# A change to a kernel

A Trainium2 kernel in raw Bass. Each change is traced through the code before it is run; then its result is given, and at the end why.

## The inputs

From the reference program:

~~~python
kernel_name = 'mk_early_fusion_d1_tok_img768_r4_2cabc1'
~~~

The reference program's inputs, by name, type and shape:

~~~text
x: float32 [8, 3, 96, 96]
txt: float32 [8, 512, 192]
L0_tok_W: float32 [192, 768]
L0_tok_b: float32 [192]
L0_attn_Wq: float32 [192, 192]
L0_attn_Wk: float32 [192, 192]
L0_attn_Wv: float32 [192, 192]
L0_attn_Wo: float32 [192, 192]
L0_attn_gammas: float32 [3]
L0_attn_gn_weight: float32 [192]
L0_attn_gn_bias: float32 [192]
L0_ffn_router_w: float32 [16, 192]
L0_ffn_w1: float32 [192, 3072]
L0_ffn_w2: float32 [3072, 192]
~~~

## The kernel

This version passes the check below. Parts that the changes do not touch are left out, as marked.

~~~python
import math
from contextlib import ExitStack
import concourse.bass as bass
from concourse import mybir
F32 = mybir.dt.float32
F32R = mybir.dt.float32r
ALU = mybir.AluOpType
ACT = mybir.ActivationFunctionType
AX = mybir.AxisListType
P = 128
B = 8
D = 192
# ... lines 13 to 15 left out
NT = -(-L // P)
LAST = L - (NT - 1) * P
HALF = L // 2
H = 3
# ... lines 20 to 32 left out
NW = len(TILE_E)
# ... lines 34 to 37 left out
W2_PARTS = NW // W2_PART
TOKENS = B * L
# ... lines 40 to 43 left out
SEG = 4
U_BANK = 3
QK_W, V_W, O_W, R_W = 512, 256, D, E
AW = QK_W + V_W + O_W + R_W
DECAY_L = 127 + L + 1
def rows(I):
    return P if I < NT - 1 else LAST
def width(t):
    return WIDTHS[t]
def down_banks(t):
    return 4 if t % 2 else 6
# ... lines 55 to 61 stand in the diff
    two_banks, third = SCORE_BANKS[hh]
    if I in (2, 3):
        return 512 * third + (I - 2) * (L - 2 * P)
    return 512 * two_banks + {0: 0, 1: L, 4: L + L - P}[I]
def nth(b, per, k):
    return b * per + k
def early_fusion(nc, patches, txt, tok_w, tok_b, gammas, gn_w, gn_b, attn_w, w1, w2, out):
# ... lines 69 to 72 left out
    def sem(name):
        return ctx.enter_context(nc.semaphore(name))
    with ctx:
        def overlay(first, later):
            made = []
            for group in (first, later):
# ... lines 79 to 91 left out
        res = [res0, res1, res2]
# ... lines 93 to 118 left out
        decay, xn, xa_hi, xa_lo, xb, q01_hi, q01_lo, k01_hi, k01_lo, q2, k2_hi, k2_lo, sc0, sc1, pr1 = both[0]
# ... lines 120 to 135 left out
        xn2 = sb("xn2", [P, SEG, 256])
# ... lines 137 to 139 left out
        rstd = sb("rstd", [P, NT])
        st6b, mvb, vepsb, rstdb = sb("st6b", [P, SEG, 6]), sb("mvb", [P, SEG, 2]), sb("vepsb", [P, SEG]), sb("rstdb", [P, SEG])
        nmr, nmrb = sb("nmr", [P, NT]), sb("nmrb", [P, SEG])
# ... lines 143 to 153 left out
        lsum = sb("lsum", [P, SEG, E])
        lmax, lsub, lexp = sb("lmax", [P, SEG]), sb("lsub", [P, SEG, E]), sb("lexp", [P, SEG, E])
        top, left = sb("top", [P, SEG, TOPK]), sb("left", [P, SEG, E])
        chosen, tsum, tinv, comb = sb("chosen", [P, SEG, E]), sb("tsum", [P, SEG]), sb("tinv", [P, SEG]), sb("comb", [P, SEG, E])
        decay_rows = nc.dram_tensor("decay_rows", [H, P * DECAY_L], F32).ap()
        comb_dram = nc.dram_tensor("comb_dram", [E, TOKENS], F32).ap()
        h_dram = nc.dram_tensor("h_dram", [TOKENS, D], F32).ap()
        out_rows = out.rearrange("b l d -> (b l) d")
        ld_aw, ld_pat, ld_gam, ld_gn = sem("ld_aw"), [sem("ld_pat0"), sem("ld_pat1")], sem("ld_gam"), sem("ld_gn")
        ld_h0, ld_h = sem("ld_h0"), sem("ld_h")
        consts = sem("consts")
# ... lines 165 to 171 stand in the diff
        v_done, v_copied = sem("v_done"), sem("v_copied")
        s_done, decayed, nm_ready = sem("s_done"), sem("decayed"), sem("nm_ready")
        exp_done, den_ready, probs_ready = sem("exp_done"), sem("den_ready"), sem("probs_ready")
        probs_scaled = sem("probs_scaled")
        pt_done, pt_copied = sem("pt_done"), sem("pt_copied")
        o_done, o_copied = sem("o_done"), sem("o_copied")
        gn_part, gn_sum, gn_var = sem("gn_part"), sem("gn_sum"), sem("gn_var")
        y_coeff, y_hi, y_lo = sem("y_coeff"), sem("y_hi"), sem("y_lo")
        wo_done, wo_added, ln2_var, xn2_ready = sem("wo_done"), sem("wo_added"), sem("ln2_var"), sem("xn2_ready")
        first_normed = sem("first_normed")
        x2t_done, x2_hi, x2_lo = sem("x2t_done"), sem("x2_hi"), sem("x2_lo")
        lg_done, l_sub, l_exp = sem("lg_done"), sem("l_sub"), sem("l_exp")
        comb_ready, ct_done, ct_copied, ct_stored = sem("comb_ready"), sem("ct_done"), sem("ct_copied"), sem("ct_stored")
        tick = {n: sem(f"tick_{n}") for n in ("dve", "pool", "pe")}
        ld_w1, ld_w2, w1_split = sem("ld_w1"), [sem("ld_w2_0"), sem("ld_w2_1")], sem("w1_split")
        rw_ready, w2_split = sem("rw_ready"), sem("w2_split")
        ld_gate = [sem(f"ld_gate{i}") for i in range(4)]
        up_done, gelu_done, gated, act_hi_ready, act_lo_ready = sem("up_done"), sem("gelu_done"), sem("gated"), sem("act_hi_ready"), sem("act_lo_ready")
        down_done, acc_a_copied, acc_r_copied = sem("down_done"), sem("acc_a_copied"), sem("acc_r_copied")
        outt_done, out_ready = sem("outt_done"), sem("out_ready")
        out_stored = [sem(f"out_stored{i}") for i in range(3)]
        h_stored, ld_res = sem("h_stored"), [sem(f"ld_res{i}") for i in range(3)]
        block = ctx.enter_context(nc.Block())
        def apart(eng, name):
            eng.sem_inc(tick[name], 1)
        def iterations(eng, body):
            body(0, tail=False, later=False, more=True, ahead=True)
            body(1, tail=True, later=False, more=True, ahead=True)
            with eng.Fori(2, B - 2) as b:
                body(b, tail=True, later=True, more=True, ahead=True)
            body(B - 2, tail=True, later=True, more=True, ahead=False)
            body(B - 1, tail=True, later=True, more=False, ahead=False)
        LB = B - 1
        STEPS = NTT * NW
        def tokens(ap, b, I):
            return ap[:rows(I), bass.ds(b, 1), I, :].rearrange("p a d -> p (a d)")
        @block.sync
        def _(sp):
            def load_h(b0, b1, s):
                src = txt[b0:b1]
                sp.dma_start(h[IMG:P, b0:b1, 0, :], src[:, 0:P - IMG, :].rearrange("b p d -> p b d")).then_inc(s, 16)
                for I in range(1, NT - 1):
                    lo = I * P - IMG
                    sp.dma_start(h[:, b0:b1, I, :], src[:, lo:lo + P, :].rearrange("b p d -> p b d")).then_inc(s, 16)
                sp.dma_start(h[0:LAST, b0:b1, NT - 1, :], src[:, TXT - LAST:TXT, :].rearrange("b p d -> p b d")).then_inc(s, 16)
            sp.dma_start(gam[:, :], gammas.partition_broadcast(P)).then_inc(ld_gam, 16)
            for i in range(2):
                part = slice(i * KT // 2, (i + 1) * KT // 2)
                sp.dma_start(pat[:, part, :], patches[:, part, :]).then_inc(ld_pat[i], 16)
                sp.dma_start(tokw[:, part, :], tok_w[:, part, :]).then_inc(ld_pat[i], 16)
            sp.dma_start(tokb[:, :], tok_b).then_inc(ld_pat[1], 16)
            load_h(0, 1, ld_h0)
            sp.dma_start(aw_raw[:, :, :], attn_w).then_inc(ld_aw, 16)
            load_h(1, B, ld_h)
            sp.dma_start(w1_raw, w1[:, :, 0:W1_SHARE]).then_inc(ld_w1, 16)
            sp.dma_start(gnw[:, :], gn_w).then_inc(ld_gn, 16)
            sp.dma_start(gnb[:, :], gn_b).then_inc(ld_gn, 16)
            sp.wait_ge(decay_built, 1)
            sp.dma_start(decay_rows.rearrange("h (p l) -> p h l", l=DECAY_L), drow[:, :, :]).then_inc(decay_stored, 16)
            sp.wait_ge(decay_stored, 16)
            shifted = decay_rows[:, 127:127 + P * (DECAY_L - 1)].rearrange("h (p l) -> p h l", l=DECAY_L - 1)
            sp.dma_start(decay[:, :, :], shifted[:, :, 0:L]).then_inc(ld_decay, 16)
            def store_ct(t):
                n = width(t)
                sp.wait_ge(ct_copied, t + 1)
                sp.dma_start(comb_dram[:, FROM[t]:FROM[t] + n], ct[:, 0:n]).then_inc(ct_stored, 16)
            def store_h(u):
                sp.wait_ge(wo_added, nth(u, 3, 3))
                dst = h_dram[bass.ds(u * L, L), :]
                src = h[:, bass.ds(u, 1), :, :].rearrange("p a t d -> p (a t) d")
                sp.dma_start(dst[0:(NT - 1) * P, :].rearrange("(t p) d -> p t d", p=P), src[:, 0:NT - 1, :]).then_inc(h_stored, 16)
                sp.dma_start(dst[(NT - 1) * P:L, :], src[0:LAST, NT - 1, :]).then_inc(h_stored, 16)
            def by_segment(ap, t):
                return ap[FROM[t]:FROM[t] + width(t), :].rearrange("(g p) d -> p g d", g=SEG)
            def load_res(t):
                if t >= 3:
                    sp.wait_ge(out_stored[t % 3], 16 * (t // 3))
                r = width(t) // SEG
                sp.dma_start(res[t % 3][:r, :, :], by_segment(h_dram, t)).then_inc(ld_res[t % 3], 16)
            def load_w2(p):
                if p >= 2:
                    sp.wait_ge(w2_split, p - 1)
                sp.dma_start(w2_raw[p % 2], w2[:, p * W2_PART:(p + 1) * W2_PART, :]).then_inc(ld_w2[p % 2], 16)
            def body(b, tail, later, more, ahead):
                if not more:
                    sp.wait_ge(h_stored, 32 * (B - 3))
                    for t in range(3):
                        load_res(t)
                sp.wait_ge(w1_split, nth(b, 1, 1))
                if more:
                    sp.dma_start(w1_raw, w1[:, :, bass.ds((b + 1) * W1_SHARE, W1_SHARE)]).then_inc(ld_w1, 16)
                else:
                    load_w2(0)
                    load_w2(1)
                if later:
                    store_h(b - 2)
            iterations(sp, body)
            def gates(t, first, end):
                n = width(t)
                for e in range(first, end):
                    last = LAST_OF[(e - 4) % E] + 1
                    if e >= 4:
                        sp.wait_ge(gated, nth(t, NW, last))
                    elif t:
                        sp.wait_ge(gated, nth(t - 1, NW, last))
                    src = comb_dram[e, FROM[t]:FROM[t] + n].partition_broadcast(P)
                    sp.dma_start(gate[e % 4][:, 0:n], src).then_inc(ld_gate[e % 4], 16)
            def store_out(t):
                sp.wait_ge(out_ready, t + 1)
                r = width(t) // SEG
                sp.dma_start(by_segment(out_rows, t), res[t % 3][:r, :, :]).then_inc(out_stored[t % 3], 16)
            store_ct(0)
            sp.wait_ge(ct_stored, 16)
# ... lines 285 to 287 left out
            store_h(LB - 1)
# ... lines 289 to 301 left out
            sp.wait_ge(h_stored, 32 * B)
            for t in range(1, NTT):
                sp.wait_ge(ct_stored, 16 * (t + 1))
# ... lines 305 to 314 left out
            for i in range(3):
                sp.wait_ge(out_stored[i], 16 * (NTT // 3))
        @block.gpsimd
        def _(pool):
            pool.memset(ident[:, :], 0.0)
            pool.drain()
# ... lines 321 to 327 left out
            pool.drain()
# ... lines 329 to 335 left out
            pool.drain()
            pool.memset(head_mean[0:HD, 0:HD], 1.0 / HD)
            pool.memset(head_mean[HD:P, HD:P], 1.0 / HD)
            pool.drain()
            def rstd_of(b, var_sem, rs, m2, ve, nmean, ready, n=NT):
# ... lines 341 to 343 left out
                pool.drain()
                pool.tensor_tensor(nmean[:, :], nmean[:, :], rs[:, :], ALU.mult).then_inc(ready, 1)
            def twice(normed, n, dst, ready):
# ... lines 347 to 352 stand in the diff
                if isinstance(b, int) and b == 0:
                    pool.wait_ge(aw_lo_ready, 1)
# ... lines 355 to 359 left out
                pool.drain()
# ... lines 361 to 363 left out
            rstd_of(0, ln1_var, rstd, mv, veps, nmr, ln1_rstd)
            pool.wait_ge(ld_gn, 32)
            def gn_coefficients(t):
                pool.wait_ge(gn_var, nth(t, 1, 1))
                pool.tensor_tensor(grstd[:, :], gvar[:, :], neg_half[:, 0:2], ALU.pow)
                pool.drain()
                pool.tensor_tensor(gscale[:, :], grstd[:, :], gnw[:, :], ALU.mult)
                pool.drain()
                pool.tensor_tensor(gsub[:, :], gtot[:, :, 0], gscale[:, :], ALU.mult)
                pool.drain()
                pool.tensor_tensor(gshift[:, :], gnb[:, :], gsub[:, :], ALU.subtract).then_inc(y_coeff, 1)
# ... lines 375 to 381 stand in the diff
                if p == 0:
                    pool.wait_ge(exp_done, nth(LB, H, H))
                pool.tensor_copy(w2_hi[:, part, :], raw[:, :, 0:P])
                pool.tensor_copy(w2_r[:, part, :], raw[:, :, P:256])
                pool.drain()
                pool.tensor_tensor(w2_lo[:, part, :], raw[:, :, 0:P], w2_hi[:, part, :], ALU.subtract)
                pool.tensor_tensor(w2_r[:, part, HD:P], raw[:, :, P + HD:256], w2_r[:, part, HD:P],
                                   ALU.subtract).then_inc(w2_split, 1)
            def body(b, tail, later, more, ahead):
                if not more:
                    second_rstd(0)
# ... lines 393 to 412 stand in the diff
        @block.scalar
        def _(sc_eng):
# ... lines 415 to 420 left out
            a.activation(emb[:, 0, :], ps[:, 0, 0:B * IMG], ACT.Identity, bias=tokb[:, 0:1])
            a.activation(emb[0:HD, 1, :], ps[0:HD, 1, 0:B * IMG], ACT.Identity, bias=tokb[0:HD, 1:2]).then_inc(emb_copied, 1)
# ... lines 423 to 427 left out
            def second_norm(t, segs=range(SEG)):
                r = width(t) // SEG
                if 0 in segs:
                    a.wait_ge(ln2_rstd, t + 1)
                for g in segs:
                    last = a.activation(xn2[:r, g, 0:D], res[t % 3][:r, g, :], ACT.Identity, bias=nmrb[:r, g:g + 1],
                                        scale=rstdb[:r, g:g + 1])
                if SEG - 1 in segs:
                    last.then_inc(ln2_normed, 1)
            def norm_apply(b, rs, nmean, rs_ready, dst, normed, tiles=range(NT)):
                a.wait_ge(rs_ready, nth(b, 1, 1))
                for I in tiles:
                    r = rows(I)
                    last = a.activation(dst[:r, I, 0:D], tokens(h, b, I), ACT.Identity, bias=nmean[:r, I:I + 1],
                                        scale=rs[:r, I:I + 1])
                last.then_inc(normed, 1)
# ... lines 444 to 462 left out
            def v_copy(b, parts):
                for i, (bank, t0, n) in enumerate(((6, 0, 2), (7, 2, 2), (3, 4, 1))):
# ... lines 465 to 470 left out
                    copy(v[:r, t0:t0 + n, P + HD:3 * P], src[:, :, HD:256]).then_inc(v_copied, 1)
            def exps(b, hh, tiles=range(NT)):
                s = hh % 2
                if hh == 0 and not (isinstance(b, int) and b == 0):
                    a.wait_ge(pt_done, nth(b - 1, 4 * H, 4 * H))
                for I in tiles:
                    if I == 0:
                        a.wait_ge(nm_ready, nth(b, 2 * H, 2 * hh + 1))
                    elif I == 1:
                        a.wait_ge(nm_ready, nth(b, 2 * H, 2 * hh + 2))
# ... lines 481 to 487 left out
            def pt_copy(b, hh, groups=(0, 1, 2, 3), banks=None):
                for g in groups:
                    bank = (banks or PT_BANKS[hh])[g]
                    a.wait_ge(pt_done, nth(b, 4 * H, 4 * hh + g + 1))
                    if g == 0:
                        last = copy(pt[:KEY_LAST, 0, :], ps[:KEY_LAST, bank, :])
                    elif g == 1:
                        copy(pt[:KEY_LAST, 1, 0:LAST], ps[:KEY_LAST, bank, 0:LAST])
                        last = copy(pt[:, 1, 64:64 + 3 * P], ps[:, bank, P:4 * P])
                    elif g == 2:
                        last = copy(pt[:, 2, :], ps[:, bank, :])
                    else:
                        last = copy(pt[:, 3, 0:3 * P], ps[:, bank, 0:3 * P])
                    last.then_inc(pt_copied, 1)
# ... lines 502 to 516 left out
            def x2_round(t, c, bank=U_BANK):
                n = width(t)
                a.wait_ge(x2t_done, nth(t, 2, c + 1))
                copy(x2[t % 2][:, 2 * c, 0:n], ps[:, bank, 0:n]).then_inc(x2_hi, 1)
            def logits_exp(t):
                r = width(t) // SEG
                a.wait_ge(l_sub, t + 1)
                a.activation(lexp[:r, :, :], lsub[:r, :, :], ACT.Exp).then_inc(l_exp, 1)
            def comb_copy(t, bank=U_BANK):
                n = width(t)
# ... lines 527 to 530 left out
            def body(b, tail, later, more, ahead):
                t = b - 1
                qk_round(b, (0,))
                if tail:
# ... lines 535 to 544 stand in the diff
                exps(b, 1, (0,))
                if tail:
                    o_copy(t, 1, 2)
                if not more:
# ... lines 549 to 551 left out
                v_copy(b, (0,))
                exps(b, 1, (2,))
                v_copy(b, (1,))
# ... lines 555 to 563 stand in the diff
                    y_whole(t, 0)
                pt_copy(b, 1, (0, 1))
                if tail:
                    y_round(t, 1)
                pt_copy(b, 1, (2, 3))
                if not more:
# ... lines 570 to 574 left out
                if more:
                    x_hi(b + 1, 0)
                    x_hi(b + 1, 1)
                exps(b, 2, (1, 2, 3, 4))
            norm_apply(0, rstd, nmr, ln1_rstd, xn, first_normed, range(DVE_TILES, NT))
            x_hi(0, 0)
            x_hi(0, 1)
            round_router()
            iterations(a, body)
            def gelu(j):
                n = width(j // NW)
                a.wait_ge(up_done, j + 1)
                if j >= 3:
                    a.wait_ge(act_lo_ready, j - 2)
                a.activation(act[j % 3][:, 0:n], ps[:, up_bank(j), 0:n], ACT.Gelu_apprx_tanh).then_inc(gelu_done, 1)
            def act_round(j):
                n = width(j // NW)
# ... lines 592 to 595 left out
            def acc_copy(t):
                n = width(t)
# ... lines 598 to 600 left out
                else:
                    a.wait_ge(y_lo, nth(LB, 2, 2))
                copy(out_a[:, 0:n], ps[:, down_banks(t), 0:n]).then_inc(acc_a_copied, 1)
            def beside_first(k):
                if k == 0:
                    pt_copy(LB, 2, (0, 1), LAST_PT)
                elif k == 1:
                    pt_copy(LB, 2, (2, 3), LAST_PT)
                elif k == 3:
                    o_copy(LB, 1, 2)
                elif k == 7:
                    y_round(LB, 0)
                    y_whole(LB, 0)
# ... lines 614 to 623 stand in the diff
                elif k == 15:
                    logits_exp(1)
                elif k == 18:
                    comb_copy(1)
            def beside(t, k):
# ... lines 629 to 632 left out
                if k == 3:
                    second_norm(t + 1, (0, 1))
                elif k == 4:
                    second_norm(t + 1, (2, 3))
# ... lines 637 to 656 left out
        def _(dve):
            dve.memset(drow[:, :, :], 0.0)
            dve.drain()
# ... lines 660 to 664 left out
            while n < L - 1:
                m = min(n, L - 1 - n)
                dve.drain()
# ... lines 668 to 676 left out
            def norm_stats(b, s6, m2, ve, signal):
                norm_parts(b, s6)
                dve.drain()
# ... lines 680 to 683 left out
            def norm_join(s6, m2, ve, signal):
                for I in range(NT):
                    dve.bn_aggr(m2[:rows(I), I, :], s6[:rows(I), I, :])
                dve.drain()
                dve.tensor_scalar(ve[:, :], m2[:, :, 1], EPS, None, ALU.add).then_inc(signal, 1)
# ... lines 689 to 704 left out
            dve.drain()
            norm_parts(0, st6, (0,))
            dve.drain()
# ... lines 708 to 725 left out
            def x_ext(b):
                for i, bank in enumerate((0, 2)):
                    dve.wait_ge(xt_done, nth(b, 2, i + 1))
                    dve.tensor_reduce(ps[:, bank + 1, SUMS:KEY_LAST],
                                      ps[:, bank, :].rearrange("p (t n) -> p t n", n=P), AX.X, ALU.add).then_inc(xt_ext, 1)
# ... lines 731 to 737 left out
            def qk_rest(b, tiles):
                for i, (dst, hi, bank) in enumerate(((q01_lo, q01_hi, 6), (q2, q2, 0), (k01_lo, k01_hi, 4), (k2_lo, k2_hi, 0))):
                    if i not in tiles:
                        continue
                    p0 = HD if dst is q2 else 0
                    dve.wait_ge(qk_hi, nth(b, 4, i + 1))
                    sub(two(dst[p0:P, :]), halves(bank, p0), two(hi[p0:P, :])).then_inc(qk_lo, 1)
            def apply_decay(b, hh):
                s = hh % 2
                for I in range(NT):
# ... lines 748 to 756 left out
                    if I in (0, NT - 1):
                        dve.drain()
                        cols = slice(0, 1) if I == 0 else slice(1, NT)
                        dve.tensor_scalar(nm[s][:, cols], mx[s][:, cols], -1.0, None, ALU.mult).then_inc(nm_ready, 1)
            def normalise(b, hh):
                s = hh % 2
                dve.wait_ge(exp_done, nth(b, H, hh + 1))
                dve.tensor_tensor(den[s][:, :], zero_score[s][:, :], lower_count[:, :], ALU.mult)
                dve.drain()
                dve.tensor_tensor(den[s][:, :], den[s][:, :], row_sum[s][:, :], ALU.add)
                dve.drain()
                last = dve.reciprocal(inv_den[s][:, :], den[s][:, :])
                if hh == 2:
                    last.then_inc(den_ready, 1)
                dve.drain()
                for I in range(2 if hh == 2 else 0, NT):
                    t = pr[s][:rows(I), OFF[I]:OFF[I] + WIDTH[I]]
                    last = dve.tensor_scalar(t, t, inv_den[s][:rows(I), I:I + 1], None, ALU.mult)
                last.then_inc(probs_ready, 1)
            def gn_stats(t, i):
                dve.wait_ge(o_copied, nth(t, 2, i + 1))
                for j in range(2):
                    dve.bn_stats(gst[:, i, 6 * j:6 * j + 6], ot[:, i, j * HALF:(j + 1) * HALF])
            def gn_partial(t):
                gn_stats(t, 1)
                dve.drain()
                for i in range(2):
                    dve.bn_aggr(gmv[:, i, :], gst[:, i, :])
                dve.drain()
# ... lines 786 to 792 stand in the diff
                dve.tensor_tensor(gtmp[:, :], gtot[:, :, 0], gtot[:, :, 0], ALU.mult)
                dve.drain()
                dve.tensor_tensor(gvar[:, :], gtot[:, :, 1], gtmp[:, :], ALU.subtract)
                dve.drain()
                dve.tensor_scalar(gvar[:, :], gvar[:, :], 0.0, EPS, ALU.max, ALU.add).then_inc(gn_var, 1)
# ... lines 798 to 802 left out
            def add_attention(t, banks, parts=(0, 1, 2)):
                for i in parts:
# ... lines 805 to 808 left out
                    src = ps[:r, bank, 0:256 * n].rearrange("p (t d) -> p t d", t=n)[:, :, 0:D]
                    dve.tensor_tensor(dst, src, dst, ALU.add).then_inc(wo_added, 1)
                dve.drain()
# ... lines 812 to 819 stand in the diff
                for g in range(SEG):
                    dve.bn_aggr(mvb[:r, g, :], st6b[:r, g, :])
                dve.drain()
                dve.tensor_scalar(vepsb[:r, :], mvb[:r, :, 1], EPS, None, ALU.add).then_inc(ln2_var, 1)
            def x2_rest(t, c, bank=U_BANK):
                n, dst = width(t), x2[t % 2]
# ... lines 826 to 830 left out
            def wide(ap, n):
                return ap.unsqueeze(2).broadcast_to([ap.shape[0], SEG, n])
            def router_shift(t, bank=U_BANK):
                r = width(t) // SEG
                dve.wait_ge(lg_done, t + 1)
                parts = ps[:r, bank, 0:SEG * 2 * E].rearrange("p (g i e) -> p g e i", g=SEG, i=2)
                dve.tensor_reduce(lsum[:r, :, :], parts, AX.X, ALU.add)
                dve.drain()
                dve.tensor_reduce(lmax[:r, :], lsum[:r, :, :], AX.X, ALU.max)
                dve.drain()
                dve.tensor_tensor(lsub[:r, :, :], lsum[:r, :, :], wide(lmax[:r, :], E), ALU.subtract).then_inc(l_sub, 1)
# ... lines 842 to 847 left out
            def router_left(t):
                r = width(t) // SEG
                dve.drain()
                for g in range(SEG):
                    dve.match_replace(left[:r, g, :], top[:r, g, :], lexp[:r, g, :], -1.0)
                dve.tensor_reduce(tsum[:r, :], top[:r, :, :], AX.X, ALU.add)
            def router_weights(t):
                r = width(t) // SEG
                dve.drain()
                dve.reciprocal(tinv[:r, :], tsum[:r, :])
                dve.tensor_scalar(left[:r, :, :], left[:r, :, :], 0.0, None, ALU.is_lt)
                dve.drain()
                dve.tensor_tensor(chosen[:r, :, :], left[:r, :, :], lexp[:r, :, :], ALU.mult)
                dve.drain()
                dve.tensor_tensor(comb[:r, :, :], chosen[:r, :, :], wide(tinv[:r, :], E), ALU.mult).then_inc(comb_ready, 1)
            def body(b, tail, later, more, ahead):
# ... lines 864 to 866 left out
                qk_rest(b, (0, 1, 2))
                if tail:
# ... lines 869 to 877 stand in the diff
                apply_decay(b, 0)
                apply_decay(b, 1)
                if not more:
                    x2_rest(0, 0, 4)
                    x2_rest(0, 1, 5)
# ... lines 883 to 893 stand in the diff
                apply_decay(b, 2)
                if tail:
                    y_rest(t, (0,))
                if ahead:
                    dve.wait_ge(ln1_rstd, nth(b, 1, 2))
                    norm_stats(b + 2, st6, mv, veps, ln1_var)
                if tail:
                    y_rest(t, (1,))
                if more:
# ... lines 903 to 906 left out
                    x_lo(b + 1, (1,))
                    if tail:
# ... lines 909 to 914 stand in the diff
            iterations(dve, body)
            def weigh(j):
                t, e = j // NW, TILE_E[j % NW]
                n = width(t)
                dve.wait_ge(gelu_done, j + 1)
                dve.wait_ge(ld_gate[e % 4], 16 * (t * (E // 4) + e // 4 + 1))
                dve.tensor_tensor(act[j % 3][:, 0:n], act[j % 3][:, 0:n], gate[e % 4][:, 0:n], ALU.mult).then_inc(gated, 1)
            def act_rest(j):
                n = width(j // NW)
                dve.wait_ge(act_hi_ready, j + 1)
                sub(act_lo[j % 3][:, 0:n], act[j % 3][:, 0:n], act_hi[j % 3][:, 0:n]).then_inc(act_lo_ready, 1)
            def acc_copy(t):
                n = width(t)
# ... lines 928 to 931 left out
            def add_out(t):
                r, bank = width(t) // SEG, down_banks(t)
                hb = res[t % 3]
                main = ps[:r, bank, :].rearrange("p (g d) -> p g d", g=SEG)
                rest = ps[:r, bank + 1, :].rearrange("p (g d) -> p g d", g=SEG)
                dve.wait_ge(outt_done, t + 1)
                dve.tensor_tensor(out_t[:r, :, :], rest[:, :, HD:P], hb[:r, :, P:D], ALU.add)
                dve.tensor_tensor(hb[:r, :, 0:P], main, hb[:r, :, 0:P], ALU.add)
# ... lines 940 to 949 stand in the diff
                elif k == 8:
                    y_rest(LB)
                elif k == 10:
                    add_attention(LB, (4, 5, 2))
# ... lines 954 to 957 left out
                elif k == 14:
                    router_shift(1)
# ... lines 960 to 998 left out
        def _(pe):
# ... lines 1000 to 1023 left out
            def x_transpose(b):
                if isinstance(b, int) and b == 0:
                    pe.wait_ge(first_normed, 2)
                else:
                    pe.wait_ge(xn_ready, nth(b - 1, 1, 1))
                    pe.wait_ge(decayed, nth(b - 1, NT * H, NT * H))
                for c in range(2):
# ... lines 1031 to 1033 left out
                    last.then_inc(xt_done, 1)
# ... lines 1035 to 1053 left out
            def values(b, tail):
                ah, al, bh, bl = weights(QK_W, QK_W + V_W)
                for I in range(NT):
                    if I == 0:
                        pe.wait_ge(decayed, nth(b, NT * H, NT))
                    if I == 2:
                        pe.wait_ge(decayed, nth(b, NT * H, 2 * NT))
# ... lines 1061 to 1067 left out
                    if I in (1, 3, 4):
                        last.then_inc(v_done, 1)
            def score_parts(hh, I):
# ... lines 1071 to 1080 stand in the diff
                            for hh, (dst, m0, m1) in enumerate(both):
                                g = slice(HD * hh, HD * hh + HD)
                                last = mm(dst, a_[g, q], b_[g, m0:m1], i == 0, i == len(passes) - 1)
                    if I in (4, 3):
                        last.then_inc(s_done, 1)
            def scores_third(b, more):
                if not more:
                    pe.wait_ge(x2_lo, nth(0, 2, 2))
                for I in TILE_ORDER:
                    q = slice(I * P, I * P + rows(I))
                    for dst, m0, m1 in score_parts(2, I):
# ... lines 1092 to 1100 stand in the diff
                ah, al, bh, bl = weights(QK_W + V_W, QK_W + V_W + O_W)
                pe.wait_ge(y_lo, nth(t, 2, 1))
                for I in range(NT):
                    r = rows(I)
# ... lines 1105 to 1107 left out
                    for i, (y, w) in enumerate(passes):
                        if I == 0 and i == 3:
                            pe.wait_ge(y_lo, nth(t, 2, 2))
                        last = mm(ps[:r, bank, at:at + D], y[:, c], w, i == 0, i == len(passes) - 1)
                    if I in (1, 3, 4):
                        last.then_inc(wo_done, 1)
            def probs_transpose(b, hh, groups=(0, 1, 2, 3), banks=None):
                s = hh % 2
                def tile(bank, at, I, J):
                    n, src = (P if J < NT - 1 else KEY_LAST), OFF[I] + (J - I) * P
                    return pe.transpose(ps[:n, bank, at:at + P], pr[s][:, src:src + n], ident[:, :])
                for g in groups:
                    bank = (banks or PT_BANKS[hh])[g]
                    if g == 0:
                        pe.wait_ge(probs_ready, nth(b, H, hh + 1))
                        if hh == 2:
                            pe.wait_ge(probs_scaled, nth(b, 1, 1))
                        for I in range(NT - 1):
                            last = tile(bank, I * P, I, NT - 1)
                    elif g == 1:
                        tile(bank, 0, NT - 1, NT - 1)
                        for I in range(3):
                            last = tile(bank, (I + 1) * P, I, 2)
                    elif g == 2:
                        for I in range(4):
                            last = tile(bank, I * P, I, 3)
                    else:
                        for I in range(2):
                            tile(bank, I * P, I, 1)
                        last = tile(bank, 2 * P, 0, 0)
                    last.then_inc(pt_done, 1)
            def attend(b, hh, main=6):
# ... lines 1140 to 1142 left out
                pe.wait_ge(pt_copied, nth(b, 4 * H, 4 * hh + 2))
# ... lines 1144 to 1146 left out
                pe.wait_ge(pt_copied, nth(b, 4 * H, 4 * hh + 3))
                mm(ps[:, main, :], v[:, 3, cols], pt[:, 2, :], False, False)
                pe.wait_ge(pt_copied, nth(b, 4 * H, 4 * hh + 4))
# ... lines 1150 to 1153 left out
            def x2_transpose(t, c, bank=U_BANK):
                r = width(t) // SEG
                if c == 0:
                    pe.wait_ge(xn2_ready, t + 1)
                    apart(pe, "pe")
                    if t >= 2:
                        pe.wait_ge(ct_copied, t)
                    elif t == 1:
                        pe.wait_ge(o_copied, nth(LB, 2, 2))
                elif bank == U_BANK:
                    pe.wait_ge(x2_lo, nth(t, 2, 1))
                for g in range(SEG):
                    last = pe.transpose(ps[:, bank, g * r:(g + 1) * r], xn2[:r, g, c * P:(c + 1) * P], ident[:r, :r])
                last.then_inc(x2t_done, 1)
            def logits(t, bank=U_BANK):
# ... lines 1169 to 1175 stand in the diff
                    x = [x2[t % 2][:, i, c] for i in range(3)]
                    near, rest = [rw[:, i, :, :].rearrange("p i e -> p (i e)") for i in range(2)]
                    last = series(ps[:r, bank, 2 * E * g:2 * E * (g + 1)], [(x[0], near), (x[1], near), (x[2], rest)])
                last.then_inc(lg_done, 1)
            def comb_transpose(t, bank=U_BANK):
                r = width(t) // SEG
                pe.wait_ge(comb_ready, t + 1)
                for g in range(SEG):
                    last = pe.transpose(ps[0:E, bank, g * r:(g + 1) * r], comb[:r, g, :], ident[:r, :r])
                last.then_inc(ct_done, 1)
            def body(b, tail, later, more, ahead):
# ... lines 1187 to 1200 stand in the diff
                    x2_transpose(0, 0, 4)
                    x2_transpose(0, 1, 5)
                values(b, tail)
                scores_third(b, more)
                probs_transpose(b, 0, (0, 1))
                pe.wait_ge(v_copied, nth(b, 3, 3))
# ... lines 1207 to 1223 stand in the diff
                    pe.wait_ge(decayed, nth(b, NT * H, 2 * NT + 1))
                    comb_transpose(0, 4)
                attend(b, 1)
                if more:
                    x_transpose(b + 1)
                if tail and more:
                    pe.wait_ge(o_copied, nth(b, 2, 1))
                    project(t, (6, 4, 5))
            x_transpose(0)
            iterations(pe, body)
            def up(j):
                t, k = divmod(j, NW)
                n = width(t)
                if j == 0:
                    pe.wait_ge(w1_split, B)
                if j in (NW, NW + 1) or 2 <= j < NW:
                    pe.wait_ge(gelu_done, j - 1)
                elif j == NW + 2:
                    pe.wait_ge(wo_added, nth(LB, 3, 3))
# ... lines 1243 to 1251 left out
            def down(j):
# ... lines 1253 to 1257 left out
                if j == 0:
                    pe.wait_ge(o_copied, nth(LB, 2, 1))
                if j == NW:
                    pe.wait_ge(wo_added, nth(LB, 3, 3))
# ... lines 1262 to 1278 left out
            def beside_first(k):
                if k == 0:
                    pe.wait_ge(wo_added, nth(LB - 1, 3, 3))
                    pe.wait_ge(ct_copied, 1)
                    probs_transpose(LB, 2, (0, 1), LAST_PT)
                elif k == 1:
                    pe.wait_ge(pt_copied, nth(LB, 4 * H, 2 * 4 + 2))
# ... lines 1286 to 1290 left out
                elif k == 9:
                    pe.wait_ge(o_copied, nth(LB, 2, 2))
                    project(LB, (4, 5, 2))
                elif k == 12:
                    x2_transpose(1, 0)
                    pe.wait_ge(wo_added, nth(LB, 3, 3))
# ... lines 1297 to 1314 left out
            project(LB - 1, (5, 2, 3))
# ... lines 1316 to 1328 left out
                if j >= NW:
                    beside(*divmod(j, NW))
# ... lines 1331 to 1336 stand in the diff
           L0_attn_gn_weight, L0_attn_gn_bias, L0_ffn_router_w, L0_ffn_w1, L0_ffn_w2):
    import concourse.bacc as bacc
# ... lines 1339 to 1341 left out
    img = f(x).reshape(B, 3, 6, 16, 6, 16).transpose(1, 3, 5, 0, 2, 4).reshape(KT, P, B * IMG)
# ... lines 1343 to 1345 left out
    w2 = f(L0_ffn_w2).reshape(NW, P, D).transpose(1, 0, 2)
    def columns(vec):
        return np.stack([vec[0:128], np.concatenate([vec[128:192], vec[128:192]])], axis=1)
    arrays = {
        "patches": img.transpose(1, 0, 2),
        "txt": f(txt),
        "tok_w": f(L0_tok_W).T.reshape(KT, P, D).transpose(1, 0, 2),
# ... lines 1353 to 1367 left out
~~~

## The check

Each version is built for the chip and then run in the instruction-level simulator with its race detector on. The run must end, and the outputs must be finite and agree with the reference within bounds. A version can fail by a data race, a semaphore race, a deadlock, NaN or inf, wrong values, a read of memory that it has not written, or a refusal by the build. The simulator fills memory that was never written with NaN and refuses most reads of bytes that still belong to an earlier tile.

## Change 1, to the kernel above

~~~diff
--- before.py
+++ after.py
@@ -55,7 +55,7 @@
 def up_bank(j):
     return j % 2 if j < NW else j % 3
 SCORE_BANKS = [(4, 6), (0, 7), (4, 2)]
-PT_BANKS = [(0, 1, 3, 0), (0, 1, 3, 0), (2, 3, 2, 3)]
+PT_BANKS = [(0, 1, 3, 0), (0, 1, 3, 0), (2, 3, 2, 7)]
 TILE_ORDER = (0, 1, 4, 2, 3)
 LAST_PT = (4, 5, 4, 5)
 def score_at(hh, I):
@@ -165,7 +165,7 @@
         decay_built, decay_stored, ld_decay = sem("decay_built"), sem("decay_stored"), sem("ld_decay")
         aw_hi_ready, aw_lo_ready = sem("aw_hi_ready"), sem("aw_lo_ready")
         emb_done, emb_copied, embt_done, embt_copied = sem("emb_done"), sem("emb_copied"), sem("embt_done"), sem("embt_copied")
-        ln1_var, ln1_rstd, ln1_normed, xn_ready = sem("ln1_var"), sem("ln1_rstd"), sem("ln1_normed"), sem("xn_ready")
+        ln1_var, ln1_rstd, xn_ready = sem("ln1_var"), sem("ln1_rstd"), sem("xn_ready")
         ln2_rstd, ln2_normed = sem("ln2_rstd"), sem("ln2_normed")
         xt_done, xt_ext, xt_hi, xt_lo = sem("xt_done"), sem("xt_ext"), sem("xt_hi"), sem("xt_lo")
         qk_done, qk_hi, qk_lo = sem("qk_done"), sem("qk_hi"), sem("qk_lo")
@@ -347,6 +347,22 @@
                 pool.wait_ge(normed, n)
                 apart(pool, "pool")
                 pool.tensor_copy(dst[:, :, D:256], dst[:, :, P:D]).then_inc(ready, 1)
+            def norm_next(b):
+                pool.wait_ge(xt_done, nth(b - 1, 2, 2))
+                apart(pool, "pool")
+                for I in range(NT):
+                    r = rows(I)
+                    pool.tensor_scalar(xn[:r, I, 0:D], tokens(h, b, I), rstd[:r, I:I + 1], nmr[:r, I:I + 1], ALU.mult, ALU.add)
+                pool.drain()
+                pool.tensor_copy(xn[:, :, D:256], xn[:, :, P:D]).then_inc(xn_ready, 1)
+            def norm_second():
+                r = width(1) // SEG
+                pool.wait_ge(ld_res[1], 16)
+                apart(pool, "pool")
+                for g in range(SEG):
+                    pool.tensor_scalar(xn2[:r, g, 0:D], res[1][:r, g, :], rstdb[:r, g:g + 1], nmrb[:r, g:g + 1], ALU.mult, ALU.add)
+                pool.drain()
+                pool.tensor_copy(xn2[:, :, D:256], xn2[:, :, P:D]).then_inc(xn2_ready, 1)
             def halve_w1(b):
                 pool.wait_ge(ld_w1, nth(b, 16, 16))
                 apart(pool, "pool")
@@ -375,7 +391,7 @@
             def second_rstd(t):
                 rstd_of(t, ln2_var, rstdb, mvb, vepsb, nmrb, ln2_rstd, SEG)
             def second_twice(t):
-                twice(ln2_normed, nth(t, 1, 1), xn2, xn2_ready)
+                twice(ln2_normed, t + 1 if t == 0 else t, xn2, xn2_ready)
             def split_w2(p):
                 part, raw = slice(p * W2_PART, (p + 1) * W2_PART), w2_raw[p % 2]
                 pool.wait_ge(ld_w2[p % 2], 16 * (p // 2 + 1))
@@ -393,20 +409,20 @@
                     second_twice(0)
                 if more:
                     rstd_of(b + 1, ln1_var, rstd, mv, veps, nmr, ln1_rstd)
+                    norm_next(b + 1)
                 halve_w1(b)
                 if tail:
                     gn_coefficients(b - 1)
-                if more:
-                    twice(ln1_normed, nth(b, 1, 1), xn, xn_ready)
+                if not more:
+                    second_rstd(1)
+                    pool.drain()
+                    pool.wait_ge(x2t_done, 2)
+                    norm_second()
             iterations(pool, body)
-            for p in range(4):
-                split_w2(p)
-            second_rstd(1)
-            for p in range(4, W2_PARTS - 1):
+            for p in range(W2_PARTS - 1):
                 split_w2(p)
             gn_coefficients(LB)
             split_w2(W2_PARTS - 1)
-            second_twice(1)
             for t in range(2, NTT):
                 second_rstd(t)
                 second_twice(t)
@@ -535,10 +551,10 @@
                     scale_probs(t)
                 qk_round(b, (1, 2))
                 if tail:
-                    pt_copy(t, 2, (0, 1))
+                    pt_copy(t, 2, (0,))
                 qk_round(b, (3,))
                 if tail:
-                    pt_copy(t, 2, (2, 3))
+                    pt_copy(t, 2, (1, 2, 3))
                 if not more:
                     second_norm(0)
                 exps(b, 0)
@@ -555,9 +571,7 @@
                 exps(b, 1, (3, 4))
                 v_copy(b, (2,))
                 pt_copy(b, 0)
-                if more:
-                    norm_apply(b + 1, rstd, nmr, ln1_rstd, xn, ln1_normed)
-                else:
+                if not more:
                     logits_exp(0)
                 if tail:
                     y_round(t, 0)
@@ -614,10 +628,6 @@
                 elif k == 8:
                     y_round(LB, 1)
                     y_whole(LB, 1)
-                elif k == 9:
-                    second_norm(1, (0, 1))
-                elif k == 10:
-                    second_norm(1, (2, 3))
                 elif k == 12:
                     x2_round(1, 0)
                     x2_round(1, 1, 2)
@@ -786,7 +796,7 @@
                 dve.tensor_tensor(gtmp[:, :], gmv[:, :, 0], gmv[:, :, 0], ALU.mult)
                 dve.drain()
                 dve.tensor_tensor(gmv[:, :, 1], gmv[:, :, 1], gtmp[:, :], ALU.add).then_inc(gn_part, 1)
-            def gn_variance(t, bank=7):
+            def gn_variance(t, bank=GN_BANK):
                 dve.wait_ge(gn_sum, nth(t, 1, 1))
                 dve.tensor_copy(gtot[:, :, :], ps[:, bank, GN_AT:GN_AT + 4].rearrange("p (i k) -> p i k", i=2))
                 dve.drain()
@@ -812,8 +822,12 @@
             def second_norm(t):
                 r = width(t) // SEG
                 dve.wait_ge(ld_res[t % 3], 16 * (t // 3 + 1))
-                if t:
-                    dve.wait_ge(ln2_normed, t)
+                if t == 1:
+                    dve.wait_ge(ln2_normed, 1)
+                elif t == 2:
+                    dve.wait_ge(xn2_ready, 2)
+                elif t:
+                    dve.wait_ge(ln2_normed, t - 1)
                 for g in range(SEG):
                     dve.bn_stats(st6b[:r, g, :], res[t % 3][:r, g, :])
                 dve.drain()
@@ -869,9 +883,9 @@
                     gn_stats(t, 0)
                 else:
                     norm_stats(b + 1, st6, mv, veps, ln1_var)
+                qk_rest(b, (3,))
                 if not more:
                     second_norm(0)
-                qk_rest(b, (3,))
                 if isinstance(b, int) and b == 0:
                     dve.wait_ge(ld_decay, 16)
                     dve.wait_ge(consts, 3)
@@ -883,11 +897,12 @@
                 normalise(b, 0)
                 if tail:
                     gn_partial(t)
+                normalise(b, 1)
+                if tail:
                     gn_variance(t)
                 if not more:
-                    router_shift(0, 7)
-                normalise(b, 1)
-                if not more:
+                    router_shift(0, GN_BANK)
+                    second_norm(1)
                     router_top(0)
                     router_left(0)
                     router_weights(0)
@@ -909,6 +924,7 @@
                         add_attention(t, (6, 4, 5), (1, 2))
                 else:
                     add_attention(t, (5, 2, 3))
+                    gn_stats(b, 0)
                 normalise(b, 2)
             x_ext(0)
             x_lo(0)
@@ -940,10 +956,7 @@
                 dve.drain()
                 dve.tensor_tensor(hb[:r, :, P:D], rest[:, :, 0:HD], out_t[:r, :, :], ALU.add).then_inc(out_ready, 1)
             def beside_first(k):
-                if k == 1:
-                    second_norm(1)
-                elif k == 3:
-                    gn_stats(LB, 0)
+                if k == 3:
                     gn_partial(LB)
                 elif k == 5:
                     gn_variance(LB, 4)
@@ -1071,10 +1084,12 @@
                 at = score_at(hh, I)
                 cuts = (0, 512, L) if I == 0 else (I * P, L)
                 return [(psf[:rows(I), at + m0 - I * P:at + m1 - I * P], m0, m1) for m0, m1 in zip(cuts, cuts[1:])]
-            def scores_pair(b):
+            def scores_pair(b, tail):
                 pe.wait_ge(qk_lo, nth(b, 4, 4))
                 passes = ((q01_hi, k01_hi), (q01_hi, k01_lo), (q01_lo, k01_hi))
                 for I in TILE_ORDER:
+                    if I == 2 and tail:
+                        pe.wait_ge(pt_copied, nth(b - 1, 4 * H, 4 * H))
                     q = slice(I * P, I * P + rows(I))
                     for both in zip(score_parts(0, I), score_parts(1, I)):
                         for i, (a_, b_) in enumerate(passes):
@@ -1092,9 +1107,7 @@
                         last = series(dst, [(q2[:, q], k[:, m0:m1]) for k in (k2_hi, k2_lo)])
                     if I in (4, 3):
                         last.then_inc(s_done, 1)
-            def gn_sums(t, bank=7):
-                if bank == 7:
-                    pe.wait_ge(v_copied, nth(t + 1, 3, 2))
+            def gn_sums(t, bank=GN_BANK):
                 pe.wait_ge(gn_part, nth(t, 1, 1))
                 mm(ps[:, bank, GN_AT:GN_AT + 4], head_mean[:, :], gmv[:, :, :].rearrange("p i k -> p (i k)"), True, True).then_inc(gn_sum, 1)
             def project(t, banks):
@@ -1169,7 +1182,6 @@
                 r = width(t) // SEG
                 pe.wait_ge(x2_lo, nth(t, 2, 2))
                 if t == 0:
-                    pe.wait_ge(v_copied, nth(LB, 3, 2))
                     pe.wait_ge(rw_ready, 1)
                 for g in range(SEG):
                     c = slice(g * r, (g + 1) * r)
@@ -1187,14 +1199,14 @@
                 t = b - 1
                 qk(b, tail, later, (0, 1, 2))
                 if tail:
-                    probs_transpose(t, 2, (0, 1))
+                    probs_transpose(t, 2, (0,))
                 qk(b, tail, later, (3,))
                 if tail:
-                    pe.wait_ge(pt_copied, nth(t, 4 * H, 2 * 4 + 2))
+                    probs_transpose(t, 2, (1,))
+                    pe.wait_ge(pt_copied, nth(t, 4 * H, 2 * 4 + 1))
                     probs_transpose(t, 2, (2, 3))
-                scores_pair(b)
-                if tail:
-                    pe.wait_ge(pt_copied, nth(t, 4 * H, 4 * H))
+                scores_pair(b, tail)
+                if tail:
                     attend(t, 2, 2)
                 if not more:
                     pe.wait_ge(decayed, nth(b, NT * H, NT))
@@ -1207,17 +1219,19 @@
                 probs_transpose(b, 0, (2,))
                 pe.wait_ge(pt_copied, nth(b, 4 * H, 1))
                 probs_transpose(b, 0, (3,))
-                if not more:
-                    logits(0, 7)
+                pe.wait_ge(pt_copied, nth(b, 4 * H, 2))
+                if not more:
+                    logits(0, GN_BANK)
                 if tail:
                     gn_sums(t)
-                if tail:
-                    pe.wait_ge(gn_var, nth(t, 1, 1))
-                if not more:
-                    pe.wait_ge(l_sub, 1)
                 attend(b, 0)
                 pe.wait_ge(pt_copied, nth(b, 4 * H, 4))
-                probs_transpose(b, 1, (0, 1, 2))
+                probs_transpose(b, 1, (0,))
+                if tail:
+                    pe.wait_ge(gn_var, nth(t, 1, 1))
+                if not more:
+                    pe.wait_ge(l_sub, 1)
+                probs_transpose(b, 1, (1, 2))
                 pe.wait_ge(pt_copied, nth(b, 4 * H, 4 + 1))
                 probs_transpose(b, 1, (3,))
                 if not more:
@@ -1331,6 +1345,7 @@
             out_transpose(NTT - 1)
 DVE_TILES = 2
 GN_AT = 256
+GN_BANK = 1
 def _stack(np, wt):
     return np.ascontiguousarray(np.stack([wt[0:128], np.concatenate([wt[128:192], wt[128:192]])], axis=1))
 def kernel(x, txt, L0_tok_W, L0_tok_b, L0_attn_Wq, L0_attn_Wk, L0_attn_Wv, L0_attn_Wo, L0_attn_gammas,
~~~

### Trace

1. The hunks, in order.
   - `PT_BANKS[2]` becomes (2,3,2,7), so group 3 moves from bank 3 to bank 7.
   - `ln1_normed` goes.
   - Pool gains `norm_next` (`xn`, `rstd`, `nmr`, `xt_done`, `xn_ready`) and `norm_second` (`xn2`, `res[1]`, `rstdb`, `nmrb`, `xn2_ready`).
   - `second_twice` gets a new `ln2_normed` count.
   - The Pool body calls `norm_next(b + 1)`, and in the last trip `second_rstd(1)`, a drain and `norm_second()`. The tail of Pool loses the old calls.
   - ACT regroups `pt_copy(t, 2, ...)` and drops `norm_apply(b + 1)` and `second_norm(1)`.
   - DVE: `gn_variance` takes `GN_BANK`, `second_norm` gets new waits, and `qk_rest(b, (3,))`, `normalise(b, 1)`, `router_shift`, `second_norm(1)` and `gn_stats(b, 0)` move.
   - PE: `scores_pair` takes `tail` and an inner wait, `gn_sums` and `logits` use bank 1 and lose `v_copied` waits, and the transposes are reordered.
   - `GN_BANK = 1` is added.

2. Is bank 7 free for head 2, group 3? Q/K tile 0 occupies the pair at bank 6, whose second half lies in bank 7, and DVE reads it in `qk_rest(b, (0, 1, 2))`. The internal waits of `qk` are left out. Tiles 1 and 3 both use bank 0 (`(q2, q2, 0)` and `(k2_lo, k2_hi, 0)`), so reuse by tile 3 calls for `qk_lo` at 4b+2, which counts tile 0's read too. The group 3 transpose follows `qk(..., (3,))` on PE. The printed lines show no conflict, though the exact wait is unseen.

3. Can the scores overwrite bank 7 before its copy? `TILE_ORDER` is (0,1,4,2,3). Tiles 0, 1 and 4 of heads 0 and 1 go to the pairs from banks 4 and 0. Only tiles 2 and 3 go to banks 6 and 7. Before I=2 there is `pe.wait_ge(pt_copied, nth(b - 1, 4 * H, 4 * H))`: 12 at b=1, 48 at b=4, 84 at b=7. That covers bank 7, and also bank 2 before `attend(t, 2, 2)`. The earlier tiles wait for `qk_lo` 4b+4. Closed.

4. Bank 2 is used by groups 0 and 2. PE waits for `2 * 4 + 1` = 9 within the batch's twelve copies before groups 2 and 3, and ACT issues `pt_copy(t, 2, (0,))` before `qk_round(b, (3,))`. Group 1 goes to bank 3 and needs no such wait. ACT then takes groups 1, 2 and 3 in the order in which PE makes them. No cycle arises.

5. Is bank 1 free for `gn_sums` and `logits`? Head 0's group 1 used bank 1, and the new `pe.wait_ge(pt_copied, nth(b, 4 * H, 2))` puts its ACT read first. Its next user is head 1's group 1, which now follows the waits on `gn_var` and `l_sub`. Could DVE read logits while PE writes the sums? DVE runs `gn_variance(t)`, which waits for `gn_sum`, before `router_shift(0, GN_BANK)`, so the PE write has finished. The removed `v_copied` waits belonged to bank 7. Closed.

6. Does putting `normalise(b, 1)` ahead of `gn_variance` form a cycle? `normalise` needs `exp_done` 3b+2; ACT finishes `exps(b, 1, (3, 4))` before `pt_copy(b, 0)`, without any group-norm result. `gn_partial` has already been issued, so PE passes `gn_part`. Head 1's group 0 then needs `probs_ready`, which DVE supplies before `gn_variance`. No hang.

7. The second-norm counts. `ln2_normed` now skips t=1. Pool waits 1 at t=0 and 2 at t=2; DVE waits 1 at t=1, `xn2_ready` 2 at t=2, and `ln2_normed` 2 at t=3. The `ln2_normed` counts match ACT's increments, and `xn2_ready` 2 matches Pool's. `norm_second` overwrites `xn2` only after `x2t_done` 2, and reads `res[1]` after `ld_res[1]` 16. Before it stand `second_rstd(1)` and an explicit `pool.drain()`, so `nmrb` is settled. The order closes.

8. `norm_next`: first, who still reads `xn`? It waits for `xt_done` 2(b-1)+2: 2 for b=1, 8 for b=4, 14 for b=7. That covers both PE transposes of the previous batch. At the other end it raises `xn_ready` to b, which `x_transpose(b)` awaits. These edges are sound. The operands are SBUF and `tensor_scalar` stays off PSUM.

9. Who writes `rstd` and `nmr`, and is that write finished? The Pool body issues `rstd_of(b + 1, ln1_var, rstd, mv, veps, nmr, ln1_rstd)` and at once `norm_next(b + 1)`. The last instruction of `rstd_of` is `pool.tensor_tensor(nmean[:, :], nmean[:, :], rs[:, :], ALU.mult).then_inc(ready, 1)`, which writes `nmr`. `rstd` itself is covered by the drain inside `rstd_of`. Between the `nmr` write and `pool.tensor_scalar(xn[...], ..., rstd[:r, I:I + 1], nmr[:r, I:I + 1], ...)` stand only `pool.wait_ge(xt_done, ...)` and `apart(pool, "pool")`.

10. Does either close the gap? At b=0 the wait is on `xt_done` ≥ 2, raised by PE's `x_transpose(0)`, which depends on `first_normed` and not on this `nmr` write; it may have been satisfied long before. `apart` is `eng.sem_inc(tick[name], 1)`, a sequencer increment not attached to the producer. The Trainium skill's PSUM page says that a sequencer-only increment is not a completion signal and that an attached increment or a drain is needed. The attached increment is `ln1_rstd`, and Pool never waits for it here. The first drain in `norm_next` comes after all five reads.

11. Could same-engine order suffice? Formerly ACT read `nmr` after `a.wait_ge(rs_ready, ...)`; that wait disappeared with the hunk. The GPSIMD page says that a core starts the next instruction after its own share. That page documents staleness only across partitions of different cores, so the silicon might be benign for these same-partition reads. Yet this kernel drains between each printed dependent Pool pair, as in `gn_coefficients`, and the sister call puts a drain before a `norm_second` whose opening also has a wait and `apart`. The access pair on `nmr` has neither drain nor producer wait and recurs for b+1 = 1 through 7.

12. Another move is `gn_stats(b, 0)` in the last trip. It waits for `o_copied` 15; ACT's copy for that trip lies in left-out lines, and PE's `down(0)` asks for the same value. `gst` is otherwise drained before `bn_aggr`. Nothing printed fails there.

13. The bank moves and counts hold up. The fault met first is the unordered write then read of `nmr` on Pool in the first body, present on every schedule and likely to be reported by the race detector. What could save it is a detector that treats Pool instructions on the same partitions as ordered. The forecast is a data race.

Verdict before the run: it fails with a data race (chance of passing: 23 in 100).

### Result

The version failed with a data race.

~~~text
RaceCondition: Single-core race (core 0)
READ(nmr) without proper synchronization with prior op WRITE(nmr) which is Pool instruction #31, but this READ is only synchronized with Pool instructions through #30.
Prior Instruction I-542 :  PL TensorTensor out=[dt.float32@nmr_set:[[5, 128], [1, 5]]] in=[dt.float32@nmr_set:[[5, 128], [1, 5]], dt.float32@rstd_set:[[5, 128], [1, 5]]] op=AluOpType.mult  update:S[ln1_rstd]++1
Current Instruction I-545 :  PL TensorScalarPtr out=[dt.float32@xn_set:[[1280, 128], [1, 192]]] in=[dt.float32@h_set+960:[[7680, 128], [1, 192]], dt.float32@rstd_set:[[5, 128], [1, 1]], dt.float32@nmr_set:[[5, 128], [1, 1]]] op0=AluOpType.mult reverse0=False op1=AluOpType.add reverse1=False apply_transpose=False is_tensor_scalar_addr=False is_scalar_tensor_tensor=False is_tensor_tensor_scan=False negate_second_output=False 
~~~

## Trying a fix

Steps 9 and 10 found it: Pool #31, I-542, is the closing multiply of `rstd_of` on `nmr`; I-545 is the `tensor_scalar` of `norm_next`, ordered only through #30. A drain before the read must supply the order, as already stands before `norm_second()`, which therefore needs no mending.

~~~diff
--- before.py
+++ after.py
@@ -349,4 +349,5 @@
                 pool.tensor_copy(dst[:, :, D:256], dst[:, :, P:D]).then_inc(ready, 1)
             def norm_next(b):
+                pool.drain()
                 pool.wait_ge(xt_done, nth(b - 1, 2, 2))
                 apart(pool, "pool")
~~~

The drain completes the `nmr` write before any of the five reads, in every trip that calls `norm_next`. It changes no semaphore count and waits only on Pool's own earlier work, so it brings no new cycle. The remaining risk is a second fault hidden by the early stop: the moved PSUM groups, or `gn_stats(b, 0)`, whose producer on ACT lies in left-out lines. The printed orders close, so a pass is more likely. Chance of passing: 76 in 100.

The patched version passed the check.

The pass confirms that the drain orders the `nmr` write before the five reads, and that no second fault stopped the check; the patched version was not run on a chip. The patch cures the fault and keeps the whole change. "must supply the order" is too strong: in `norm_next`, `pool.wait_ge(ln1_rstd, nth(b, 1, 1))` before the reads would supply it too. The moved banks and counts passed together; no run tested them alone.

## Why change 1 failed

The message shows the rule: a Pool read of what an earlier Pool instruction wrote must be ordered after that write's completion, by a drain or by a wait that can pass only once the write has completed, such as one on the producer's attached semaphore. Before the change ACT did this work, and its wait in `norm_apply` gave that order. The GPSIMD page of the Trainium skill states the chip hazard for partitions that a different core wrote. Here both operands start at partition 0, so each core reads its own partitions; whether its later scalar read could still be stale is not settled here.

The trace in hindsight. The forecast was right. Steps 9 and 10 decided it, and they hold. The result settles the doubt of steps 11 and 13: the detector does not treat same-partition Pool instructions as ordered. The pass of the patched version, which keeps the bank and count changes, agrees with steps 3 to 7 as far as the simulator goes. Steps 2 and 12 rested partly on left-out lines, and the pass showed no fault there.

To carry over. When work moves onto the engine that produces its operand, check that the old cross-engine wait is replaced by a drain or by a wait that can pass only after the producer has completed, such as one on the producer's own semaphore; a wait on an increment that does not depend on the producer and a bare `sem_inc` do not replace it.
